# A change to a kernel

A Trainium2 kernel in raw Bass. Each change is traced through the code before it is run; then its result is given, and at the end why.

## The inputs

From the reference program:

~~~python
kernel_name = 'mk_gnn_preln_d2_gnn_r8_89a80f'
~~~

The reference program's inputs, by name, type and shape:

~~~text
x: float32 [6250, 64]
src: int32 [206250]
dst: int32 [206250]
edge_attr_64: float32 [206250, 64]
edge_weight: float32 [206250]
L0_gnn_W1: float32 [128, 64]
L0_gnn_b1: float32 [64]
L0_gnn_W2: float32 [64, 64]
L0_gnn_b2: float32 [64]
L0_gnn_U1: float32 [128, 64]
L0_gnn_c1: float32 [64]
L0_gnn_U2: float32 [64, 64]
L0_gnn_c2: float32 [64]
~~~

## The kernel

This version passes the check below. Parts that the changes do not touch are left out, as marked.

~~~python
from contextlib import ExitStack
import concourse.bass as bass
from concourse import mybir
ALU = mybir.AluOpType
ACT = mybir.ActivationFunctionType
F32 = mybir.dt.float32
I32 = mybir.dt.int32
AX_X = mybir.AxisListType.X
ds = bass.ds
P = 128
D = 64
T = 8
GE = P * T
W = 48
RING = 3
NP = 125
BLK = 5
CN = NP * BLK
BC = BLK * D
FAR = -20000.0
def steps(eng, count, unroll, body):
    assert count % unroll == 0
    for slot in range(unroll):
        body(slot, slot)
    with eng.Fori(1, count // unroll) as turn:
        for slot in range(unroll):
            body(turn * unroll + slot, slot)
def wait_step(eng, sem, g, each=1):
    if not isinstance(g, int) or g >= 0:
        eng.wait_ge(sem, (g + 1) * each)
def build(nc, x, src, dst, edge_attr, edge_weight, w1, b1, w2, b2, u1, c1, u2, c2, out):
    N = x.shape[0]
    E = src.shape[0]
    NB = N // NP
    CHUNKS = NB // BLK
    FULL = E // GE
    GROUPS = FULL + 1
    OVERLAP = FULL * GE - (E - GE)
    HALF_A = GROUPS - 97
    HALF = (HALF_A, GROUPS - HALF_A)
    PARAMETERS = 11
    WINDOWS = -(-N // W)
    assert N == NB * NP and NB == CHUNKS * BLK and CHUNKS % 2 == 0 and FULL % RING == 0
    table1 = nc.dram_tensor("table1", (N, D), F32, kind="Internal").ap()
    table2 = nc.dram_tensor("table2", (N, D), F32, kind="Internal").ap()
    with ExitStack() as ctx:
        def sb(name, shape, dt=F32):
            return ctx.enter_context(nc.sbuf_tensor(name, shape, dt))
        def psum(name, shape):
            return ctx.enter_context(nc.psum_tensor(name, shape, F32))
        def sem(name):
            return ctx.enter_context(nc.semaphore(name))
        x_all = sb("x_all", [NP, NB * D])
        cent = sb("cent", [NP, NB * D])
        row_sum = sb("row_sum", [NP, NB])
        mean = sb("mean", [NP, NB])
        var = sb("var", [NP, NB])
        std = sb("std", [NP, NB])
        rstd = sb("rstd", [NP, NB])
        h_stage = sb("h_stage", [NP, 2, BC])
        row_stage = sb("row_stage", [NP, 2, BC])
        node_cols = sb("node_cols", [P, N])
        hT = node_cols[0:D + 1, :]
        sq = node_cols[0:NP, 0:NB * D]
        acc1 = sb("acc1", [D + 1, N + W])
        late = sb("late", [P, N + W])
        acc2 = late[0:D, :]
        t_stage = sb("t_stage", [D, 2, CN])
        early = late[:, 0:6 * GE].rearrange("g (k h e) -> g k h e", k=3, h=2)
        wgt_g = early[:, 0]
        dst_i = early[:, 1].bitcast(I32)
        src_i = early[:, 2].bitcast(I32)
        key_g = sb("key_g", [P, GE])
        hi = sb("hi", [P, 2])
        lo = sb("lo", [P, 2])
        base = sb("base", [P, 2])
        bad = sb("bad", [P, 2])
        above = sb("above", [P, 2])
        bad_all = sb("bad_all", [P, 1])
        fast_f = sb("fast_f", [P, 1])
        fast_i = sb("fast_i", [P, 1], I32)
        base_row = sb("base_row", [1, GROUPS], I32)
        rel = sb("rel", [P, GROUPS, T])
        idx = sb("idx", [P, GROUPS + RING, T], I32)
        wgt = sb("wgt", [P, GROUPS, T])
        idx_ring = sb("idx_ring", [P, RING, T], I32)
        ea_ring = sb("ea_ring", [P, RING, T * D])
        eaT = sb("eaT", [P, RING, T // 2, P])
        rows = sb("rows", [P, RING, T, D])
        pre = sb("pre", [P, RING, T, D])
        hid = sb("hid", [P, RING, T, D + 1])
        hot = sb("hot", [P, RING, T, W])
        key_now = sb("key_now", [P, RING, T])
        ident = sb("ident", [P, P])
        ones = sb("ones", [P, P])
        iota = sb("iota", [P, W])
# ... lines 97 to 107 left out
        pair = [psum(f"pair{i}", [P, 2, 512]) for i in range(4)]
        def wide(slot):
            return pair[slot][0:D, :, :].rearrange("f b n -> f (b n)")[:, 0:BLK * P].rearrange(
                "f (b n) -> f b n", n=P)
# ... lines 112 to 116 left out
        wgt_loaded = sem("wgt_loaded")
        par_loaded = sem("par_loaded")
        consts_set = sem("consts_set")
        pool_step = sem("pool_step")
        pe_held = sem("pe_held")
        pool_held = sem("pool_held")
        ones_set = sem("ones_set")
        key_made = sem("key_made")
        key_turned = sem("key_turned")
        key_kept = sem("key_kept")
        range_made = sem("range_made")
        bad_made = sem("bad_made")
        bad_summed = sem("bad_summed")
        fast_made = sem("fast_made")
# ... lines 131 to 148 left out
        t1_made = sem("t1_made")
        t1_staged = sem("t1_staged")
        t1_stored = [sem(f"t1_stored{s}") for s in range(2)]
        acc2_set = sem("acc2_set")
        c2_added = sem("c2_added")
        idx_ready = sem("idx_ready")
        gathered = [sem(f"gathered{s}") for s in range(RING)]
# ... lines 156 to 164 left out
        acc_added = sem("acc_added")
        turn_made = sem("turn_made")
        group_done = sem("group_done")
        above_made = sem("above_made")
        bad_counted = sem("bad_counted")
# ... lines 170 to 178 left out
        x1_made = sem("x1_made")
        h2_staged = sem("h2_staged")
        t2_stored = [sem(f"t2_stored{s}") for s in range(2)]
        a_staged = sem("a_staged")
        a_turned = sem("a_turned")
        out_staged = sem("out_staged")
        out_stored = [sem(f"out_stored{s}") for s in range(2)]
        def blocks(dram, c):
            return dram[ds(c * CN, CN), :].rearrange("(b p) f -> p b f", p=NP)
        def chunked(t, c):
            return t[:, ds(c * BC, BC)]
        def by_block(ap):
            return ap.rearrange("p (b f) -> p b f", f=D)
        def spread(ap, n):
            return ap.rearrange("p (b o) -> p b o", o=1).to_broadcast([ap.shape[0], ap.shape[1], n])
        def group_rows(dram, h):
            g0, n = (0, HALF[0]) if h == 0 else (HALF[0], HALF[1] - 1)
            return dram[g0 * GE:(g0 + n) * GE].rearrange("(g e) -> g e", e=GE), n
        def edge_row(g):
            return E - GE if isinstance(g, int) and g == FULL else g * GE
        def gathered_wait(eng, g, slot, before):
            turns = -(-(before - slot) // RING) if before else 0
            if isinstance(g, int):
                eng.wait_ge(gathered[slot], (g // RING + 1 + turns) * 16 * T)
            else:
                eng.wait_ge(gathered[slot], ((g - slot) // RING + 1 + turns) * 16 * T)
        block = ctx.enter_context(nc.Block())
        @block.sync
        def _(sp):
            sp.dma_start(by_block(x_all[:, :]), x.rearrange("(b p) f -> p b f", p=NP)).then_inc(x_loaded, 16)
            def load_groups(tile, dram, loaded):
                for h in range(2):
                    source, n = group_rows(dram, h)
                    sp.dma_start(tile[0:n, h, :], source).then_inc(loaded, 16)
                n = HALF[1] - 1
                sp.dma_start(tile[n:n + 1, 1, :],
                             dram[E - GE:E].rearrange("(o e) -> o e", o=1)).then_inc(loaded, 16)
            load_groups(src_i, src, src_loaded)
            load_groups(dst_i, dst, dst_loaded)
            load_groups(wgt_g, edge_weight, wgt_loaded)
            def load_ea(g, slot):
                wait_step(sp, ea_turned, g - RING)
                rows_of = edge_attr[ds(edge_row(g), GE), :].rearrange("(p t) f -> p (t f)", t=T)
                sp.dma_start(ea_ring[:, slot, :], rows_of).then_inc(ea_loaded[slot], 16)
# ... lines 223 to 228 left out
            def store_t2(c, slot):
                wait_step(sp, h2_staged, c)
                sp.dma_start(blocks(table2, c), by_block(h_stage[:, slot, :])).then_inc(t2_stored[slot], 16)
            steps(sp, CHUNKS, 2, store_t2)
            def store_out(c, slot):
                wait_step(sp, out_staged, c)
                sp.dma_start(blocks(out, c), by_block(row_stage[:, slot, :])).then_inc(out_stored[slot], 16)
            steps(sp, CHUNKS, 2, store_out)
            for s in range(2):
                sp.wait_ge(t1_stored[s], 16 * CHUNKS // 2)
                sp.wait_ge(t2_stored[s], 16 * CHUNKS // 2)
                sp.wait_ge(out_stored[s], 16 * CHUNKS // 2)
        @block.gpsimd
        def _(pool):
# ... lines 243 to 252 left out
            for to, of in ((w1a[:, :], w1[0:D, :]), (w1b2[0:D, 0:D], w1[D:2 * D, :]),
# ... lines 254 to 257 left out
                           (b1_bc[:, :], b1.rearrange("(o f) -> o f", o=1).to_broadcast([NP, D])),
                           (c2_bc[:, :], c2.rearrange("(o f) -> o f", o=1).to_broadcast([NP, D]))):
                pool.dma_start(to, of).then_inc(par_loaded, 16)
            pool.memset(hid[:, :, :, D:D + 1], 1.0).then_inc(consts_set, 1)
            pool.memset(idx[:, GROUPS:, :], 0).then_inc(consts_set, 1)
            pool.memset(acc1[:, :], 0.0).then_inc(consts_set, 1)
            def gather(table, g, slot, used, before, refills):
                wait_step(pool, idx_ready, g + refills)
                wait_step(pool, used, g - RING + before)
                pool.sem_inc(pool_held, 1)
                for t in range(T):
                    pool.indirect_dma_start(
                        out=rows[:, slot, t, :], out_offset=None, in_=table,
                        in_offset=bass.IndirectOffsetOnAxis(ap=idx_ring[:, slot, t:t + 1], axis=0),
                    ).then_inc(gathered[slot], 16)
# ... lines 273 to 277 left out
            gather(table1, FULL, 0, pre_made, 0, 0)
            pool.wait_ge(pre_made, GROUPS)
            for s in range(2):
                pool.wait_ge(t2_stored[s], 16 * CHUNKS // 2)
            steps(pool, FULL, RING, lambda g, slot: gather(table2, g, slot, group_done, GROUPS, GROUPS + RING))
            gather(table2, FULL, 0, group_done, GROUPS, GROUPS + RING)
        @block.scalar
        def _(act):
            def layer_norm(n):
                act.wait_ge(ln_cent, n)
                act.activation(sq[:, :], cent[:, :], ACT.Square).then_inc(ln_sq, 1)
                act.wait_ge(ln_var, n)
                act.activation(std[:, :], var[:, :], ACT.Sqrt, bias=eps[0:NP, :], scale=1.0 / D).then_inc(ln_std, 1)
                act.wait_ge(ln_norm, n)
            def refill_idx(g, slot):
                act.copy(idx_ring[:, slot, :], idx[:, ds(g, 1), :].rearrange("p o t -> p (o t)")
                         if not isinstance(g, int) else idx[:, g, :]).then_inc(idx_ready, 1)
# ... lines 295 to 302 left out
                act.copy(t_stage[:, slot, :].rearrange("f (b n) -> f b n", n=NP),
                         wide(slot)[:, :, 0:NP]).then_inc(hT_staged, 1)
            steps(act, CHUNKS, 2, stage_h)
            act.wait_ge(consts_set, 8)
            act.wait_ge(key_kept, 4)
            for s in range(RING):
                refill_idx(s, s)
# ... lines 310 to 331 left out
            for s in range(RING):
                refill_idx(s, s)
            def pass2(g, slot):
                wait_step(act, group_done, g + GROUPS)
                refill_idx(g + RING, slot)
            steps(act, FULL, RING, pass2)
            act.wait_ge(turn_made, 2)
            def stage_a(c, slot):
                wait_step(act, a_turned, c - 2)
                act.copy(t_stage[:, slot, :], acc2[:, ds(c * CN, CN)]).then_inc(a_staged, 1)
            steps(act, CHUNKS, 2, stage_a)
        @block.tensor
        def _(pe):
# ... lines 345 to 349 left out
            pe.wait_ge(w2_kept, 1)
            pe.matmul(pair[3][0:D + 1, 1, 0:D], w2bT[:, :], u1b[:, :], start=True, stop=True).then_inc(w2u_made, 1)
            pe.wait_ge(w2u_kept, 1)
            def turn(k):
                h = k % 2
                n = HALF[h]
                if k < 4:
                    pe.wait_ge(key_made, k + 1)
                for q in range(2):
                    if 2 * k + q >= 2:
                        pe.wait_ge(key_kept, 2 * k + q - 1)
                    for t in range(4):
                        source = (key_g if k < 4 else wgt_g[:, h, :])[0:n, :].rearrange("g (p t) -> g t p", t=T)[:, 4 * q + t, :]
                        last = pe.transpose(pair[3][:, q, t * P:t * P + n], source, ident[0:n, 0:n])
                    last.then_inc(key_turned, 1)
            for k in range(2):
                turn(k)
            def chunk1(c, slot):
# ... lines 368 to 376 left out
                for b in range(BLK):
                    last = pe.matmul(tall(slot)[:, b * D:(b + 1) * D], t_stage[:, slot, b * NP:(b + 1) * NP],
                                     w1a[:, :], start=True, stop=True)
                last.then_inc(t1_made, 1)
            steps(pe, CHUNKS, 2, chunk1)
            pe.wait_ge(key_kept, 4)
            pe.wait_ge(bad_made, 2)
            pe.matmul(pair[3][:, 0, 0:2], ones[:, :], bad[:, :], start=True, stop=True).then_inc(bad_summed, 1)
            for h in range(2):
                pe.wait_ge(range_made, 3 * 2 + 1 + h)
                pe.transpose(pair[3][0:1, 1, h * P:h * P + HALF[h]], base[0:HALF[h], h:h + 1],
                             ident[0:HALF[h], 0:HALF[h]]).then_inc(base_turned, 1)
            pe.wait_ge(base_made, 1)
            for k in range(2, 4):
                turn(k)
            pe.wait_ge(wgt_loaded, 48)
            for k in range(4, 6):
                turn(k)
            pe.wait_ge(key_kept, 12)
            pe.wait_ge(consts_set, 8)
            pe.wait_ge(fast_made, 2)
            fast = pe.value_load(fast_i[0:1, 0:1], min_val=0, max_val=1)
            def products(g, slot):
                pe.wait_ge(ea_loaded[slot], g // RING * 16 + 16) if isinstance(g, int) else \
                    pe.wait_ge(ea_loaded[slot], (g - slot) // RING * 16 + 16)
                wait_step(pe, eaT_kept, g - RING)
                for a in range(T // 2):
                    last = pe.transpose(pair[slot][:, 0, a * P:(a + 1) * P],
                                        ea_ring[:, slot, a * P:(a + 1) * P], ident[:, :])
                last.then_inc(ea_turned, 1)
                wait_step(pe, eaT_kept, g)
                wait_step(pe, pre_made, g - RING)
                for a in range(T // 2):
                    last = pe.matmul(pair[slot][:, 1, a * P:(a + 1) * P], eaT[:, slot, a, :], w1b2[:, :],
                                     start=True, stop=True)
                last.then_inc(q_made, 1)
            def segment(lhs, slot, bank, m):
                for t in range(T):
                    last = pe.matmul(pair[3][0:m, bank, 0:W], lhs[:, slot, t, 0:m], hot[:, slot, t, :],
                                     start=(t == 0), stop=(t == T - 1))
                return last
            def fast1(g, slot):
                products(g, slot)
                wait_step(pe, hot_made, g)
                wait_step(pe, hid_made, g)
                wait_step(pe, acc_added, g - 1)
                segment(hid, slot, 0, D + 1).then_inc(group_done, 1)
            def fast2(g, slot):
                wait_step(pe, hot_weighed, g)
                gathered_wait(pe, g, slot, GROUPS)
                wait_step(pe, acc_added, g + GROUPS - 1)
                segment(rows, slot, 0, D).then_inc(group_done, 1)
            def slow1(g, slot):
                products(g, slot)
                wait_step(pe, hid_made, g)
                windows(lambda: segment(hid, slot, 0, D + 1), whot_made, g, g)
            def slow2(g, slot):
                gathered_wait(pe, g, slot, GROUPS)
                windows(lambda: segment(rows, slot, 0, D), whot_weighed, g, g + GROUPS)
# ... lines 436 to 450 left out
            def chunk2(c, slot):
# ... lines 452 to 462 left out
                for b in range(BLK):
                    last = pe.matmul(tall(slot)[:, b * D:(b + 1) * D], t_stage[:, slot, b * NP:(b + 1) * NP],
                                     u2_s[:, :], start=True, stop=True)
                last.then_inc(up_made, 1)
            steps(pe, CHUNKS, 2, chunk2)
            with pe.If(fast > 0):
                steps(pe, FULL, RING, fast2)
                fast2(FULL, 0)
            with pe.Else():
                steps(pe, FULL, RING, slow2)
                slow2(FULL, 0)
# ... lines 474 to 483 left out
        def _(dve):
            def layer_norm(n):
                xv, cv = by_block(x_all[:, :]), by_block(cent[:, :])
                dve.tensor_reduce(row_sum[:, :], xv, AX_X, ALU.add).then_inc(ln_sum, 1)
                dve.wait_ge(ln_sum, n)
                dve.tensor_scalar(mean[:, :], row_sum[:, :], 1.0 / D, None, ALU.mult).then_inc(ln_mean, 1)
                dve.wait_ge(ln_mean, n)
                dve.tensor_tensor(cv, xv, spread(mean[:, :], D), ALU.subtract).then_inc(ln_cent, 1)
                dve.wait_ge(ln_sq, n)
                dve.tensor_reduce(var[:, :], by_block(sq[:, :]), AX_X, ALU.add).then_inc(ln_var, 1)
                dve.wait_ge(ln_std, n)
                dve.reciprocal(rstd[:, :], std[:, :]).then_inc(ln_rstd, 1)
                dve.wait_ge(ln_rstd, n)
                dve.tensor_tensor(cv, cv, spread(rstd[:, :], D), ALU.mult).then_inc(ln_norm, 1)
            dve.wait_ge(consts_set, 8)
            dve.wait_ge(x_loaded, 16)
            layer_norm(1)
            dve.wait_ge(w2_turned, 1)
            dve.tensor_copy(w2bT[:, :], pair[3][0:D, 0, 0:D + 1]).then_inc(w2_kept, 1)
            dve.wait_ge(w2u_made, 1)
            dve.tensor_copy(w2u[:, :], pair[3][0:D + 1, 1, 0:D]).then_inc(w2u_kept, 1)
            def keep(k, to):
                h = k % 2
                g0, n = h * HALF[0], HALF[h]
                for q in range(2):
                    dve.wait_ge(key_turned, 2 * k + q + 1)
                    dve.tensor_copy(to[:, g0:g0 + n, 4 * q:4 * q + 4].rearrange("p g t -> p t g"),
                                    pair[3][:, q, :].rearrange("p (t g) -> p t g", g=P)[:, :, 0:n]).then_inc(key_kept, 1)
# ... lines 512 to 540 left out
            for h in range(2):
                n = HALF[h]
                dve.scalar_tensor_tensor(out=bad[0:n, h:h + 1], in0=lo[0:n, h:h + 1], scalar=base[0:n, h:h + 1],
                                         in1=above[0:n, h:h + 1], op0=ALU.is_lt, op1=ALU.add).then_inc(bad_made, 1)
            dve.wait_ge(bad_summed, 1)
            dve.tensor_reduce(bad_all[:, :], pair[3][:, 0, 0:2], AX_X, ALU.add).then_inc(bad_counted, 1)
            dve.wait_ge(bad_counted, 1)
            dve.tensor_scalar(fast_f[:, :], bad_all[:, :], 0.5, None, ALU.is_lt).then_inc(fast_made, 1)
            dve.wait_ge(fast_made, 1)
            dve.tensor_copy(fast_i[:, :], fast_f[:, :]).then_inc(fast_made, 1)
            for h in range(2):
                dve.tensor_tensor(base[0:HALF[h], h:h + 1], base[0:HALF[h], h:h + 1], fast_f[0:HALF[h], :],
# ... lines 553 to 558 left out
            for k in range(2, 4):
                n = HALF[k - 2]
                dve.wait_ge(key_turned, 2 * k)
                made = dve.tensor_scalar(key_g[0:n, :], dst_i[0:n, k - 2, :], base[0:n, k - 2:k - 1], None, ALU.subtract)
                if k == 3:
                    made.then_inc(last_made, 1)
                    dve.wait_ge(last_made, 1)
                    dve.memset(key_g[n - 1:n, 0:OVERLAP], FAR).then_inc(key_made, 1)
                else:
                    made.then_inc(key_made, 1)
                keep(k, rel)
            dve.wait_ge(wgt_loaded, 48)
            for k in range(4, 6):
                keep(k, wgt)
            dve.memset(acc2, 0.0).then_inc(acc2_set, 1)
            dve.tensor_tensor(by_block(x_all[:, :]), by_block(x_all[:, :]),
                              c2_bc[:, :].rearrange("p (o f) -> p o f", o=1).to_broadcast([NP, NB, D]),
                              ALU.add).then_inc(c2_added, 1)
            dve.wait_ge(base_made, 1)
            dve.wait_ge(fast_made, 2)
            dve.wait_ge(consts_set, 8)
            dve.wait_ge(acc2_set, 1)
            fast = dve.value_load(fast_i[0:1, 0:1], min_val=0, max_val=1)
            iota_bc = iota[:, :].rearrange("p (o w) -> p o w", o=1).to_broadcast([P, T, W])
            def over_window(ap):
                return ap.rearrange("p (t o) -> p t o", o=1).to_broadcast([P, T, W])
            def at_group(table, g):
                return table[:, g, :] if isinstance(g, int) else table[:, ds(g, 1), :].rearrange("p o t -> p (o t)")
# ... lines 587 to 592 left out
            def accumulate(acc, m, start, n, done):
                to = acc[:, ds(start, W)]
                dve.tensor_tensor(to, to, pair[3][0:m, 0, 0:W], ALU.add).then_inc(done, 1)
            def fast1(g, slot):
# ... lines 597 to 600 left out
                add_product(g, slot)
                wait_step(dve, group_done, g)
                wait_step(dve, acc_added, g - 1)
                accumulate(acc1, D + 1, start, g, acc_added)
            def fast2(g, slot):
                wait_step(dve, group_done, g - RING + GROUPS)
                dve.tensor_tensor(hot[:, slot, :, :], iota_bc, over_window(at_group(rel, g)),
                                  ALU.is_equal).then_inc(hot_made, 1)
                start = dve.value_load(base_row[0:1, ds(g, 1)], min_val=0, max_val=N)
                wait_step(dve, hot_made, g + GROUPS)
                dve.tensor_tensor(hot[:, slot, :, :], hot[:, slot, :, :], over_window(at_group(wgt, g)),
                                  ALU.mult).then_inc(hot_weighed, 1)
                wait_step(dve, group_done, g + GROUPS)
                wait_step(dve, acc_added, g + GROUPS - 1)
                accumulate(acc2, D, start, g, acc_added)
            def windows(acc, m, g, slot, done, weigh):
                n0 = (g + done) * WINDOWS
                dve.tensor_copy(key_now[:, slot, :], at_group(rel, g)).then_inc(key_moved, 1)
# ... lines 619 to 636 left out
            def slow2(g, slot):
                windows(acc2, D, g, slot, GROUPS, True)
                dve.wait_ge(group_done, g + 1 + GROUPS)
# ... lines 640 to 651 left out
            steps(dve, CHUNKS, 2, chunk2)
            dve.wait_ge(x1_made, CHUNKS)
            layer_norm(2)
            with dve.If(fast > 0):
                steps(dve, FULL, RING, fast2)
                fast2(FULL, 0)
                dve.wait_ge(acc_added, 2 * GROUPS)
            with dve.Else():
                steps(dve, FULL, RING, slow2)
                slow2(FULL, 0)
# ... lines 662 to 669 left out
_INS = ['x', 'src', 'dst', 'edge_attr_64', 'edge_weight', 'L0_gnn_W1', 'L0_gnn_b1', 'L0_gnn_W2', 'L0_gnn_b2',
        'L0_gnn_U1', 'L0_gnn_c1', 'L0_gnn_U2', 'L0_gnn_c2']
def kernel(**inputs):
# ... lines 673 to 678 left out
    for name in _INS:
        a = _np.ascontiguousarray(inputs[name])
        arrays[f"in_{name}_dram"] = a
        args.append(nc.dram_tensor(f"in_{name}_dram", a.shape, _mybir.dt.from_np(a.dtype), kind="ExternalInput").ap())
    shape = _np.asarray(inputs['x']).shape
    args.append(nc.dram_tensor("out_0_dram", shape, _mybir.dt.float32, kind="ExternalOutput").ap())
# ... lines 685 to 688 left out
~~~

## The check

Each version is built for the chip and then run in the instruction-level simulator with its race detector on. The run must end, and the outputs must be finite and agree with the reference within bounds. A version can fail by a data race, a semaphore race, a deadlock, NaN or inf, wrong values, a read of memory that it has not written, or a refusal by the build. The simulator fills memory that was never written with NaN and refuses most reads of bytes that still belong to an earlier tile.

## Change 1, to the kernel above

~~~diff
--- before.py
+++ after.py
@@ -5,7 +5,10 @@
 ACT = mybir.ActivationFunctionType
 F32 = mybir.dt.float32
 I32 = mybir.dt.int32
+BF16 = mybir.dt.bfloat16
+F16 = mybir.dt.float16
 AX_X = mybir.AxisListType.X
+AX_XY = mybir.AxisListType.XY
 ds = bass.ds
 P = 128
 D = 64
@@ -17,6 +20,10 @@
 BLK = 5
 CN = NP * BLK
 BC = BLK * D
+WT = 7
+BATCH = RING * T
+DRING = 4
+PARTS = 3
 FAR = -20000.0
 def steps(eng, count, unroll, body):
     assert count % unroll == 0
@@ -36,10 +43,13 @@
     FULL = E // GE
     GROUPS = FULL + 1
     OVERLAP = FULL * GE - (E - GE)
-    HALF_A = GROUPS - 97
-    HALF = (HALF_A, GROUPS - HALF_A)
+    BATCHES = 32
+    HALF = (GROUPS - RING * BATCHES, RING * BATCHES)
+    NHI = -(-N // P)
+    NLAST = N - (NHI - 1) * P
     PARAMETERS = 11
     WINDOWS = -(-N // W)
+    assert HALF[0] % RING == 1
     assert N == NB * NP and NB == CHUNKS * BLK and CHUNKS % 2 == 0 and FULL % RING == 0
     table1 = nc.dram_tensor("table1", (N, D), F32, kind="Internal").ap()
     table2 = nc.dram_tensor("table2", (N, D), F32, kind="Internal").ap()
@@ -51,7 +61,10 @@
         def sem(name):
             return ctx.enter_context(nc.semaphore(name))
         x_all = sb("x_all", [NP, NB * D])
-        cent = sb("cent", [NP, NB * D])
+        mid = sb("mid", [P, NB * D])
+        cent = mid[0:NP, :]
+        h2 = mid[:, 0:(NHI - 1) * D].rearrange("p (h f) -> p h f", f=D)
+        h2_last = sb("h2_last", [P, D])
         row_sum = sb("row_sum", [NP, NB])
         mean = sb("mean", [NP, NB])
         var = sb("var", [NP, NB])
@@ -59,10 +72,11 @@
         rstd = sb("rstd", [NP, NB])
         h_stage = sb("h_stage", [NP, 2, BC])
         row_stage = sb("row_stage", [NP, 2, BC])
-        node_cols = sb("node_cols", [P, N])
+        nodes = sb("nodes", [P, 2 * N + W])
+        node_cols = nodes[:, 0:N]
         hT = node_cols[0:D + 1, :]
         sq = node_cols[0:NP, 0:NB * D]
-        acc1 = sb("acc1", [D + 1, N + W])
+        acc1 = nodes[0:D + 1, N:]
         late = sb("late", [P, N + W])
         acc2 = late[0:D, :]
         t_stage = sb("t_stage", [D, 2, CN])
@@ -74,7 +88,7 @@
         hi = sb("hi", [P, 2])
         lo = sb("lo", [P, 2])
         base = sb("base", [P, 2])
-        bad = sb("bad", [P, 2])
+        bad = sb("bad", [P, 3])
         above = sb("above", [P, 2])
         bad_all = sb("bad_all", [P, 1])
         fast_f = sb("fast_f", [P, 1])
@@ -84,11 +98,30 @@
         idx = sb("idx", [P, GROUPS + RING, T], I32)
         wgt = sb("wgt", [P, GROUPS, T])
         idx_ring = sb("idx_ring", [P, RING, T], I32)
-        ea_ring = sb("ea_ring", [P, RING, T * D])
-        eaT = sb("eaT", [P, RING, T // 2, P])
+        rings = sb("rings", [P, NHI * BATCH * WT])
+        ea_ring = rings[:, 0:RING * T * D].rearrange("p (s f) -> p s f", s=RING)
+        eaT = rings[:, RING * T * D:2 * RING * T * D].rearrange("p (s a e) -> p s a e", s=RING, e=P)
+        pre = rings[:, 2 * RING * T * D:3 * RING * T * D].rearrange("p (s t f) -> p s t f", s=RING, f=D)
+        hid_end = 3 * RING * T * D + RING * T * (D + 1)
+        hid = rings[:, 3 * RING * T * D:hid_end].rearrange("p (s t f) -> p s t f", s=RING, f=D + 1)
         rows = sb("rows", [P, RING, T, D])
-        pre = sb("pre", [P, RING, T, D])
-        hid = sb("hid", [P, RING, T, D + 1])
+        adjacency = [nodes[:, 0:NHI * BATCH * WT].rearrange("p (h c) -> p h c", h=NHI),
+                     rings[:, :].rearrange("p (h c) -> p h c", h=NHI)]
+        d_key = rings[0:HALF[1], hid_end:hid_end + GE]
+        d_hi = rings[0:HALF[1], hid_end + GE:hid_end + 2 * GE].bitcast(I32)
+        assert hid_end + 2 * GE <= NHI * BATCH * WT
+        t_base = sb("t_base", [HALF[1], T])
+        t_hi = sb("t_hi", [HALF[1], 1])
+        t_lo = sb("t_lo", [HALF[1], 1])
+        t_above = sb("t_above", [HALF[1], 1])
+        tile_row = sb("tile_row", [1, HALF[1], T], I32)
+        tile_key = sb("tile_key", [P, T, HALF[1]])
+        tile_lo = sb("tile_lo", [P, T, HALF[1]])
+        tile_w = sb("tile_w", [P, PARTS, T, HALF[1]])
+        tile_wb = sb("tile_wb", [P, T, HALF[1]], BF16)
+        hot_key = sb("hot_key", [P, DRING, NHI * WT], BF16)
+        hot_lo = sb("hot_lo", [P, DRING, PARTS, P], BF16)
+        iota_key = sb("iota_key", [P, NHI * WT], F16)
         hot = sb("hot", [P, RING, T, W])
         key_now = sb("key_now", [P, RING, T])
         ident = sb("ident", [P, P])
@@ -117,6 +150,19 @@
         wgt_loaded = sem("wgt_loaded")
         par_loaded = sem("par_loaded")
         consts_set = sem("consts_set")
+        t_base_made = sem("t_base_made")
+        t_rel_made = sem("t_rel_made")
+        t_range_made = sem("t_range_made")
+        t_above_made = sem("t_above_made")
+        t_hi_made = sem("t_hi_made")
+        t_lo_made = sem("t_lo_made")
+        w_split = sem("w_split")
+        h2_loaded = sem("h2_loaded")
+        tile_hot = sem("tile_hot")
+        tile_made = sem("tile_made")
+        tile_kept = sem("tile_kept")
+        tile_added = sem("tile_added")
+        applied = sem("applied")
         pool_step = sem("pool_step")
         pe_held = sem("pe_held")
         pool_held = sem("pool_held")
@@ -183,6 +229,8 @@
         a_turned = sem("a_turned")
         out_staged = sem("out_staged")
         out_stored = [sem(f"out_stored{s}") for s in range(2)]
+        def build_bank(i):
+            return pair[i // 2][:, i % 2, 0:NHI * WT]
         def blocks(dram, c):
             return dram[ds(c * CN, CN), :].rearrange("(b p) f -> p b f", p=NP)
         def chunked(t, c):
@@ -191,28 +239,30 @@
             return ap.rearrange("p (b f) -> p b f", f=D)
         def spread(ap, n):
             return ap.rearrange("p (b o) -> p b o", o=1).to_broadcast([ap.shape[0], ap.shape[1], n])
-        def group_rows(dram, h):
-            g0, n = (0, HALF[0]) if h == 0 else (HALF[0], HALF[1] - 1)
-            return dram[g0 * GE:(g0 + n) * GE].rearrange("(g e) -> g e", e=GE), n
-        def edge_row(g):
-            return E - GE if isinstance(g, int) and g == FULL else g * GE
+        def edge_row(place):
+            return E - GE if isinstance(place, int) and place == 0 else (place - 1) * GE
         def gathered_wait(eng, g, slot, before):
             turns = -(-(before - slot) // RING) if before else 0
             if isinstance(g, int):
                 eng.wait_ge(gathered[slot], (g // RING + 1 + turns) * 16 * T)
             else:
                 eng.wait_ge(gathered[slot], ((g - slot) // RING + 1 + turns) * 16 * T)
+        def rest_of_half(eng, body):
+            with eng.Fori(BATCHES, (HALF[0] - 1) // RING) as turn:
+                for slot in range(RING):
+                    body(turn * RING + slot, slot)
+            body(HALF[0] - 1, 0)
         block = ctx.enter_context(nc.Block())
         @block.sync
         def _(sp):
             sp.dma_start(by_block(x_all[:, :]), x.rearrange("(b p) f -> p b f", p=NP)).then_inc(x_loaded, 16)
             def load_groups(tile, dram, loaded):
-                for h in range(2):
-                    source, n = group_rows(dram, h)
-                    sp.dma_start(tile[0:n, h, :], source).then_inc(loaded, 16)
-                n = HALF[1] - 1
-                sp.dma_start(tile[n:n + 1, 1, :],
-                             dram[E - GE:E].rearrange("(o e) -> o e", o=1)).then_inc(loaded, 16)
+                sp.dma_start(tile[0:1, 0, :], dram[E - GE:E].rearrange("(o e) -> o e", o=1)).then_inc(loaded, 16)
+                split = (HALF[0] - 1) * GE
+                sp.dma_start(tile[1:HALF[0], 0, :],
+                             dram[0:split].rearrange("(g e) -> g e", e=GE)).then_inc(loaded, 16)
+                sp.dma_start(tile[0:HALF[1], 1, :],
+                             dram[split:FULL * GE].rearrange("(g e) -> g e", e=GE)).then_inc(loaded, 16)
             load_groups(src_i, src, src_loaded)
             load_groups(dst_i, dst, dst_loaded)
             load_groups(wgt_g, edge_weight, wgt_loaded)
@@ -230,6 +280,10 @@
                 wait_step(sp, h2_staged, c)
                 sp.dma_start(blocks(table2, c), by_block(h_stage[:, slot, :])).then_inc(t2_stored[slot], 16)
             steps(sp, CHUNKS, 2, store_t2)
+            for s in range(2):
+                sp.wait_ge(t2_stored[s], 16 * CHUNKS // 2)
+            sp.dma_start(h2, table2[0:(NHI - 1) * P, :].rearrange("(h p) f -> p h f", p=P)).then_inc(h2_loaded, 16)
+            sp.dma_start(h2_last[0:NLAST, :], table2[(NHI - 1) * P:N, :]).then_inc(h2_loaded, 16)
             def store_out(c, slot):
                 wait_step(sp, out_staged, c)
                 sp.dma_start(blocks(out, c), by_block(row_stage[:, slot, :])).then_inc(out_stored[slot], 16)
@@ -258,6 +312,9 @@
                            (b1_bc[:, :], b1.rearrange("(o f) -> o f", o=1).to_broadcast([NP, D])),
                            (c2_bc[:, :], c2.rearrange("(o f) -> o f", o=1).to_broadcast([NP, D]))):
                 pool.dma_start(to, of).then_inc(par_loaded, 16)
+            pool.iota(iota_key[:, :], [[1, NHI * WT]], base=0, channel_multiplier=0,
+                      allow_small_or_imprecise_dtypes=True).then_inc(consts_set, 1)
+            pool.memset(h2_last[:, :], 0.0).then_inc(consts_set, 1)
             pool.memset(hid[:, :, :, D:D + 1], 1.0).then_inc(consts_set, 1)
             pool.memset(idx[:, GROUPS:, :], 0).then_inc(consts_set, 1)
             pool.memset(acc1[:, :], 0.0).then_inc(consts_set, 1)
@@ -279,8 +336,16 @@
             pool.wait_ge(pre_made, GROUPS)
             for s in range(2):
                 pool.wait_ge(t2_stored[s], 16 * CHUNKS // 2)
-            steps(pool, FULL, RING, lambda g, slot: gather(table2, g, slot, group_done, GROUPS, GROUPS + RING))
-            gather(table2, FULL, 0, group_done, GROUPS, GROUPS + RING)
+            def gather2(g, slot):
+                gather(table2, g, slot, group_done, GROUPS, GROUPS + RING)
+            pool.wait_ge(fast_made, 2)
+            fast = pool.value_load(fast_i[0:1, 0:1], min_val=0, max_val=1)
+            with pool.If(fast > 0):
+                steps(pool, HALF[0] - 1, RING, gather2)
+                gather2(HALF[0] - 1, 0)
+            with pool.Else():
+                steps(pool, FULL, RING, gather2)
+                gather2(FULL, 0)
         @block.scalar
         def _(act):
             def layer_norm(n):
@@ -303,7 +368,7 @@
                 act.copy(t_stage[:, slot, :].rearrange("f (b n) -> f b n", n=NP),
                          wide(slot)[:, :, 0:NP]).then_inc(hT_staged, 1)
             steps(act, CHUNKS, 2, stage_h)
-            act.wait_ge(consts_set, 8)
+            act.wait_ge(consts_set, 10)
             act.wait_ge(key_kept, 4)
             for s in range(RING):
                 refill_idx(s, s)
@@ -334,7 +399,27 @@
             def pass2(g, slot):
                 wait_step(act, group_done, g + GROUPS)
                 refill_idx(g + RING, slot)
-            steps(act, FULL, RING, pass2)
+            def dense_turn(j, b):
+                if not isinstance(j, int):
+                    act.wait_ge(applied, j - 1)
+                for u in range(RING):
+                    for t in range(T):
+                        i = j * BATCH + u * T + t
+                        act.wait_ge(tile_made, i + 1)
+                        c = (u * T + t) * WT
+                        act.copy(adjacency[b][:, :, c:c + WT],
+                                 build_bank(t % DRING).rearrange("p (h w) -> p h w", w=WT)).then_inc(tile_kept, 1)
+                        if t == 3 and (u or not isinstance(j, int) or j):
+                            pass2(j * RING + u - 1, (u - 1) % RING)
+            act.wait_ge(fast_made, 2)
+            fast = act.value_load(fast_i[0:1, 0:1], min_val=0, max_val=1)
+            with act.If(fast > 0):
+                steps(act, BATCHES, 2, dense_turn)
+                pass2(RING * BATCHES - 1, RING - 1)
+                rest_of_half(act, pass2)
+            with act.Else():
+                steps(act, FULL, RING, pass2)
+                pass2(FULL, 0)
             act.wait_ge(turn_made, 2)
             def stage_a(c, slot):
                 wait_step(act, a_turned, c - 2)
@@ -351,16 +436,22 @@
             pe.matmul(pair[3][0:D + 1, 1, 0:D], w2bT[:, :], u1b[:, :], start=True, stop=True).then_inc(w2u_made, 1)
             pe.wait_ge(w2u_kept, 1)
             def turn(k):
-                h = k % 2
+                h = k % 2 if k < 6 else 1
                 n = HALF[h]
-                if k < 4:
-                    pe.wait_ge(key_made, k + 1)
+                if k not in (4, 5, 8):
+                    pe.wait_ge(key_made, k + 1 if k < 4 else k - 1 if k < 8 else k - 2)
                 for q in range(2):
                     if 2 * k + q >= 2:
                         pe.wait_ge(key_kept, 2 * k + q - 1)
-                    for t in range(4):
-                        source = (key_g if k < 4 else wgt_g[:, h, :])[0:n, :].rearrange("g (p t) -> g t p", t=T)[:, 4 * q + t, :]
-                        last = pe.transpose(pair[3][:, q, t * P:t * P + n], source, ident[0:n, 0:n])
+                    for t in range(4 * q, 4 * q + 4):
+                        if k < 6:
+                            of = key_g[0:n, :] if k < 4 else wgt_g[0:n, h, :]
+                            of = of.rearrange("g (p t) -> g t p", t=T)[:, t, :]
+                        elif k < 9:
+                            of = (d_key, key_g[0:n, :], wgt_g[0:n, 1, :])[k - 6][:, t * P:(t + 1) * P]
+                        else:
+                            of = t_base[:, t:t + 1]
+                        last = pe.transpose(pair[3][0:of.shape[1], q, (t % 4) * P:(t % 4) * P + n], of, ident[0:n, 0:n])
                     last.then_inc(key_turned, 1)
             for k in range(2):
                 turn(k)
@@ -380,8 +471,8 @@
                 last.then_inc(t1_made, 1)
             steps(pe, CHUNKS, 2, chunk1)
             pe.wait_ge(key_kept, 4)
-            pe.wait_ge(bad_made, 2)
-            pe.matmul(pair[3][:, 0, 0:2], ones[:, :], bad[:, :], start=True, stop=True).then_inc(bad_summed, 1)
+            pe.wait_ge(bad_made, 3)
+            pe.matmul(pair[3][:, 0, 0:3], ones[:, :], bad[:, :], start=True, stop=True).then_inc(bad_summed, 1)
             for h in range(2):
                 pe.wait_ge(range_made, 3 * 2 + 1 + h)
                 pe.transpose(pair[3][0:1, 1, h * P:h * P + HALF[h]], base[0:HALF[h], h:h + 1],
@@ -392,8 +483,10 @@
             pe.wait_ge(wgt_loaded, 48)
             for k in range(4, 6):
                 turn(k)
-            pe.wait_ge(key_kept, 12)
-            pe.wait_ge(consts_set, 8)
+            for k in range(6, 10):
+                turn(k)
+            pe.wait_ge(key_kept, 20)
+            pe.wait_ge(consts_set, 10)
             pe.wait_ge(fast_made, 2)
             fast = pe.value_load(fast_i[0:1, 0:1], min_val=0, max_val=1)
             def products(g, slot):
@@ -421,11 +514,40 @@
                 wait_step(pe, hid_made, g)
                 wait_step(pe, acc_added, g - 1)
                 segment(hid, slot, 0, D + 1).then_inc(group_done, 1)
-            def fast2(g, slot):
+            def segment2(g, slot, bank):
                 wait_step(pe, hot_weighed, g)
                 gathered_wait(pe, g, slot, GROUPS)
-                wait_step(pe, acc_added, g + GROUPS - 1)
-                segment(rows, slot, 0, D).then_inc(group_done, 1)
+                segment(rows, slot, bank, D).then_inc(group_done, 1)
+            def apply(b, low, high):
+                for hi in range(low, high):
+                    of = h2_last[:, :] if hi == NHI - 1 else h2[:, hi, :]
+                    last = pe.matmul(pair[2][0:D, b % 2, 0:BATCH * WT], of, adjacency[b % 2][:, hi, :],
+                                     start=(hi == 0), stop=(hi == NHI - 1))
+                return last
+            def dense_turn(j, b):
+                first = isinstance(j, int) and j == 0
+                for u in range(RING):
+                    for t in range(T):
+                        i = j * BATCH + u * T + t
+                        pe.wait_ge(tile_hot, i + 1)
+                        wait_step(pe, tile_kept, i - DRING)
+                        for k in range(PARTS):
+                            last = pe.matmul(build_bank(t % DRING), hot_lo[:, t % DRING, k, :],
+                                             hot_key[:, t % DRING, :], start=(k == 0), stop=(k == PARTS - 1))
+                        last.then_inc(tile_made, 1)
+                        if not first:
+                            if u == 0 and t == 0:
+                                pe.wait_ge(tile_kept, j * BATCH)
+                                if isinstance(j, int):
+                                    pe.wait_ge(h2_loaded, 32)
+                                else:
+                                    pe.wait_ge(tile_added, (j - 2) * BATCH)
+                            low = 2 * (u * T + t)
+                            last = apply(1 - b, low, NHI if low == 2 * BATCH - 2 else low + 2)
+                            if low == 2 * BATCH - 2:
+                                last.then_inc(applied, 1)
+                    wait_step(pe, acc_added, j * RING + u - 2 + GROUPS)
+                    segment2(j * RING + u, u, (b * RING + u) % 2)
             def slow1(g, slot):
                 products(g, slot)
                 wait_step(pe, hid_made, g)
@@ -465,9 +587,16 @@
                                      u2_s[:, :], start=True, stop=True)
                 last.then_inc(up_made, 1)
             steps(pe, CHUNKS, 2, chunk2)
+            pe.wait_ge(x1_made, CHUNKS)
             with pe.If(fast > 0):
-                steps(pe, FULL, RING, fast2)
-                fast2(FULL, 0)
+                steps(pe, BATCHES, 2, dense_turn)
+                pe.wait_ge(tile_kept, BATCHES * BATCH)
+                pe.wait_ge(tile_added, (BATCHES - 2) * BATCH)
+                apply(BATCHES - 1, 0, NHI).then_inc(applied, 1)
+                def rest(g, slot):
+                    pe.wait_ge(acc_added, g + GROUPS)
+                    segment2(g, slot, 0)
+                rest_of_half(pe, rest)
             with pe.Else():
                 steps(pe, FULL, RING, slow2)
                 slow2(FULL, 0)
@@ -495,7 +624,7 @@
                 dve.reciprocal(rstd[:, :], std[:, :]).then_inc(ln_rstd, 1)
                 dve.wait_ge(ln_rstd, n)
                 dve.tensor_tensor(cv, cv, spread(rstd[:, :], D), ALU.mult).then_inc(ln_norm, 1)
-            dve.wait_ge(consts_set, 8)
+            dve.wait_ge(consts_set, 10)
             dve.wait_ge(x_loaded, 16)
             layer_norm(1)
             dve.wait_ge(w2_turned, 1)
@@ -542,8 +671,24 @@
                 n = HALF[h]
                 dve.scalar_tensor_tensor(out=bad[0:n, h:h + 1], in0=lo[0:n, h:h + 1], scalar=base[0:n, h:h + 1],
                                          in1=above[0:n, h:h + 1], op0=ALU.is_lt, op1=ALU.add).then_inc(bad_made, 1)
+            n = HALF[1]
+            def tiles(ap):
+                return ap.rearrange("g (t e) -> g t e", t=T)
+            dve.tensor_copy(t_base[:, :], tiles(dst_i[0:n, 1, :])[:, :, 0]).then_inc(t_base_made, 1)
+            dve.wait_ge(t_base_made, 1)
+            dve.tensor_tensor(tiles(d_key), tiles(dst_i[0:n, 1, :]),
+                              t_base[:, :].rearrange("g (t o) -> g t o", o=1).to_broadcast([n, T, P]),
+                              ALU.subtract).then_inc(t_rel_made, 1)
+            dve.wait_ge(t_rel_made, 1)
+            dve.tensor_reduce(t_hi[:, :], d_key, AX_X, ALU.max).then_inc(t_range_made, 1)
+            dve.tensor_reduce(t_lo[:, :], d_key, AX_X, ALU.min).then_inc(t_range_made, 1)
+            dve.wait_ge(t_range_made, 2)
+            dve.tensor_scalar(t_above[:, :], t_hi[:, :], WT - 0.5, None, ALU.is_gt).then_inc(t_above_made, 1)
+            dve.wait_ge(t_above_made, 1)
+            dve.scalar_tensor_tensor(out=bad[0:n, 2:3], in0=t_lo[:, :], scalar=0.0, in1=t_above[:, :],
+                                     op0=ALU.is_lt, op1=ALU.add).then_inc(bad_made, 1)
             dve.wait_ge(bad_summed, 1)
-            dve.tensor_reduce(bad_all[:, :], pair[3][:, 0, 0:2], AX_X, ALU.add).then_inc(bad_counted, 1)
+            dve.tensor_reduce(bad_all[:, :], pair[3][:, 0, 0:3], AX_X, ALU.add).then_inc(bad_counted, 1)
             dve.wait_ge(bad_counted, 1)
             dve.tensor_scalar(fast_f[:, :], bad_all[:, :], 0.5, None, ALU.is_lt).then_inc(fast_made, 1)
             dve.wait_ge(fast_made, 1)
@@ -560,23 +705,53 @@
                 n = HALF[k - 2]
                 dve.wait_ge(key_turned, 2 * k)
                 made = dve.tensor_scalar(key_g[0:n, :], dst_i[0:n, k - 2, :], base[0:n, k - 2:k - 1], None, ALU.subtract)
-                if k == 3:
+                if k == 2:
                     made.then_inc(last_made, 1)
                     dve.wait_ge(last_made, 1)
-                    dve.memset(key_g[n - 1:n, 0:OVERLAP], FAR).then_inc(key_made, 1)
+                    dve.memset(key_g[0:1, 0:OVERLAP], FAR).then_inc(key_made, 1)
                 else:
                     made.then_inc(key_made, 1)
                 keep(k, rel)
             dve.wait_ge(wgt_loaded, 48)
             for k in range(4, 6):
                 keep(k, wgt)
+            n = HALF[1]
+            dve.tensor_scalar(d_hi, src_i[0:n, 1, :], 7, None, ALU.arith_shift_right).then_inc(t_hi_made, 1)
+            dve.wait_ge(t_hi_made, 1)
+            dve.scalar_tensor_tensor(out=d_key, in0=d_hi, scalar=float(WT), in1=d_key, op0=ALU.mult,
+                                     op1=ALU.add).then_inc(key_made, 1)
+            dve.wait_ge(key_made, 5)
+            dve.tensor_scalar(d_hi, src_i[0:n, 1, :], P - 1, None, ALU.bitwise_and).then_inc(t_lo_made, 1)
+            dve.wait_ge(t_lo_made, 1)
+            dve.wait_ge(key_turned, 8)
+            dve.tensor_copy(key_g[0:n, :], d_hi).then_inc(key_made, 1)
+            def keep_tiles(k, to):
+                for q in range(2):
+                    dve.wait_ge(key_turned, 2 * k + q + 1)
+                    dve.tensor_copy(to[:, 4 * q:4 * q + 4, :],
+                                    pair[3][0:to.shape[0], q, :].rearrange("p (t g) -> p t g", g=P)[:, :, 0:n]
+                                    ).then_inc(key_kept, 1)
+            keep_tiles(6, tile_key[:, :, :])
+            keep_tiles(7, tile_lo[:, :, :])
+            keep_tiles(8, tile_w[:, 0, :, :])
+            keep_tiles(9, tile_row[:, :, :].rearrange("o g t -> o t g"))
+            dve.wait_ge(key_kept, 18)
+            for k in range(PARTS - 1):
+                if k:
+                    dve.wait_ge(w_split, 3 * k)
+                dve.tensor_copy(tile_wb[:, :, :], tile_w[:, k, :, :]).then_inc(w_split, 1)
+                dve.wait_ge(w_split, 3 * k + 1)
+                dve.tensor_tensor(tile_w[:, k + 1, :, :], tile_w[:, k, :, :], tile_wb[:, :, :],
+                                  ALU.subtract).then_inc(w_split, 1)
+                dve.wait_ge(w_split, 3 * k + 2)
+                dve.tensor_copy(tile_w[:, k, :, :], tile_wb[:, :, :]).then_inc(w_split, 1)
             dve.memset(acc2, 0.0).then_inc(acc2_set, 1)
             dve.tensor_tensor(by_block(x_all[:, :]), by_block(x_all[:, :]),
                               c2_bc[:, :].rearrange("p (o f) -> p o f", o=1).to_broadcast([NP, NB, D]),
                               ALU.add).then_inc(c2_added, 1)
             dve.wait_ge(base_made, 1)
             dve.wait_ge(fast_made, 2)
-            dve.wait_ge(consts_set, 8)
+            dve.wait_ge(consts_set, 10)
             dve.wait_ge(acc2_set, 1)
             fast = dve.value_load(fast_i[0:1, 0:1], min_val=0, max_val=1)
             iota_bc = iota[:, :].rearrange("p (o w) -> p o w", o=1).to_broadcast([P, T, W])
@@ -602,17 +777,67 @@
                 wait_step(dve, group_done, g)
                 wait_step(dve, acc_added, g - 1)
                 accumulate(acc1, D + 1, start, g, acc_added)
-            def fast2(g, slot):
+            def group_hot(g, slot):
                 wait_step(dve, group_done, g - RING + GROUPS)
                 dve.tensor_tensor(hot[:, slot, :, :], iota_bc, over_window(at_group(rel, g)),
                                   ALU.is_equal).then_inc(hot_made, 1)
-                start = dve.value_load(base_row[0:1, ds(g, 1)], min_val=0, max_val=N)
                 wait_step(dve, hot_made, g + GROUPS)
                 dve.tensor_tensor(hot[:, slot, :, :], hot[:, slot, :, :], over_window(at_group(wgt, g)),
                                   ALU.mult).then_inc(hot_weighed, 1)
+            def add_group(g, bank):
+                start = dve.value_load(base_row[0:1, ds(g, 1)], min_val=0, max_val=N)
                 wait_step(dve, group_done, g + GROUPS)
-                wait_step(dve, acc_added, g + GROUPS - 1)
-                accumulate(acc2, D, start, g, acc_added)
+                wait_step(dve, acc_added, g - 1 + GROUPS)
+                to = acc2[:, ds(start, W)]
+                dve.tensor_tensor(to, to, pair[3][0:D, bank, 0:W], ALU.add).then_inc(acc_added, 1)
+            def tile_bases(place):
+                return nc.values_load_multi_w_load_instructions(
+                    tile_row[0:1, ds(place, 1), :].rearrange("o g t -> o (g t)"),
+                    engines=[mybir.EngineType.DVE], min_val=0, max_val=N)[1]
+            def add_tile(start, i, bank):
+                to = acc2[:, ds(start, WT)]
+                dve.tensor_tensor(to, to, pair[2][0:D, bank, i * WT:(i + 1) * WT], ALU.add).then_inc(tile_added, 1)
+            def dense_turn(j, b):
+                first = isinstance(j, int)
+                for u in range(RING):
+                    g = j * RING + u
+                    group_hot(g, u)
+                    if not first:
+                        starts = tile_bases(g - 2 * RING)
+                        if u == 0:
+                            dve.wait_ge(applied, j - 1)
+                    for t in range(T):
+                        i = j * BATCH + u * T + t
+                        s = t % DRING
+                        wait_step(dve, tile_made, i - DRING)
+                        dve.tensor_scalar(hot_key[:, s, :], iota_key[:, :], tile_key[:, t, ds(g, 1)], None, ALU.is_equal)
+                        for k in range(PARTS):
+                            last = dve.tensor_scalar(hot_lo[:, s, k, :], iota_key[:, 0:P], tile_lo[:, t, ds(g, 1)],
+                                                     tile_w[:, k, t, ds(g, 1)], ALU.is_equal, ALU.mult)
+                        last.then_inc(tile_hot, 1)
+                        if not first:
+                            if t in (0, 4):
+                                dve.wait_ge(acc_added, g - 1 + GROUPS + (t == 4))
+                            if t or u:
+                                dve.wait_ge(tile_added, (j - 2) * BATCH + u * T + t)
+                            elif True:
+                                wait_step(dve, tile_added, (j - 2) * BATCH - 1)
+                            add_tile(starts[t], u * T + t, b)
+                        if t == 3 and not (first and j + u == 0):
+                            if not first:
+                                dve.wait_ge(tile_added, (j - 2) * BATCH + u * T + 4)
+                            add_group(g - 1, (b + u + 1) % 2)
+            def add_batch(b):
+                dve.wait_ge(applied, b + 1)
+                for u in range(RING):
+                    starts = tile_bases(b * RING + u)
+                    for t in range(T):
+                        dve.wait_ge(tile_added, b * BATCH + u * T + t)
+                        add_tile(starts[t], u * T + t, b % 2)
+                dve.wait_ge(tile_added, (b + 1) * BATCH)
+            def rest(g, slot):
+                group_hot(g, slot)
+                add_group(g, 0)
             def windows(acc, m, g, slot, done, weigh):
                 n0 = (g + done) * WINDOWS
                 dve.tensor_copy(key_now[:, slot, :], at_group(rel, g)).then_inc(key_moved, 1)
@@ -653,9 +878,14 @@
             dve.wait_ge(x1_made, CHUNKS)
             layer_norm(2)
             with dve.If(fast > 0):
-                steps(dve, FULL, RING, fast2)
-                fast2(FULL, 0)
-                dve.wait_ge(acc_added, 2 * GROUPS)
+                steps(dve, BATCHES, 2, dense_turn)
+                dve.wait_ge(tile_added, (BATCHES - 2) * BATCH)
+                add_group(RING * BATCHES - 1, 1)
+                dve.wait_ge(acc_added, RING * BATCHES + GROUPS)
+                add_batch(BATCHES - 2)
+                rest_of_half(dve, rest)
+                dve.wait_ge(acc_added, HALF[0] + GROUPS)
+                add_batch(BATCHES - 1)
             with dve.Else():
                 steps(dve, FULL, RING, slow2)
                 slow2(FULL, 0)
~~~

### Trace

1. Hunks in order.
- Constants and dtypes: BF16, F16, `AX_XY`, `WT = 7`, `BATCH = 24`, `DRING = 4`, `PARTS = 3`.
- `HALF` becomes `(GROUPS - 96, 96)`; `NHI`, `NLAST` and an assert are new.
- `cent` becomes a view of `mid`, and `h2` aliases it; `h2_last` is new.
- `node_cols` and `acc1` become views of `nodes`.
- `bad` grows to three columns.
- `ea_ring`, `eaT`, `pre`, `hid`, `d_key` and `d_hi` become views of `rings`; `adjacency` overlays `nodes` and `rings`. Tile buffers `t_*`, `tile_*`, `hot_key`, `hot_lo` and `iota_key` are new.
- Thirteen semaphores are added; `build_bank` uses `pair[0]` and `pair[1]`.
- Edge order: the tail group becomes place 0; `load_groups` is rewritten.
- SP loads `h2` after table2 is stored. Pool sets two more constants and branches on `fast`.
- ACT gets `dense_turn`, and so does PE, with `apply` in `pair[2]`. `turn(k)` is extended to k = 6..9.
- The `bad` sum has three columns, and `consts_set` waits go 8 to 10.
- DVE: tile range test, `d_key`, `keep_tiles`, weight split, `dense_turn`, `add_batch`, `rest`.

2. Sizes. `late[:, 0:6 * GE]` needs N + 48 >= 6144, and N is a multiple of 1250, so N is at least 6250. With N = 6250, NHI = 49, `hid_end` = 4608 + 1560 = 6168, and 6168 + 2048 = 8216 <= 49 * 168 = 8232, so the assert holds. A build bank holds 343 fp32 of 512, and `apply` writes 168 columns, one bank. `h2` takes 3072 of the 3200 columns. The SBUF total cannot be formed, because some `sb` lines are left out.

3. Does the new edge order agree everywhere? Place 0 is `dram[E - GE:E]`, and `edge_row(0)` gives `E - GE`; place p gives `(p - 1) * GE`, matching `tile[1:HALF[0], 0, :]` from `dram[0:split]` and half 1 from `split`. The overlap mask is now `key_g[0:1, 0:OVERLAP]` at k == 2, which is half 0. Three DMAs still make 48 on each load semaphore. Consistent.

4. `consts_set`: two pool increments are added, and the printed waits ask for 10. The earlier constants in lines 243 to 252 are not printed. The printed waits follow the increase.

5. Setup order on PE: `turn(0)`, `turn(1)`, chunk1, the `bad` matmul, base transposes, then turns 2, 3, 4, 5 and the new 6..9. Each turn gives two increments of `key_turned`. The new wait is
`if k not in (4, 5, 8): pe.wait_ge(key_made, k + 1 if k < 4 else k - 1 if k < 8 else k - 2)`.
By hand: k = 0..3 wait 1, 2, 3, 4; k = 6 waits 5; k = 7 waits 6; k = 9 waits 7.

6. Who increments `key_made`, and how often? Printed DVE increments: one for k == 2 (the FAR memset, since `made` there goes to `last_made`), one for k == 3 (`made.then_inc(key_made, 1)`), one at the `d_key` `scalar_tensor_tensor`, one at `dve.tensor_copy(key_g[0:n, :], d_hi)`. The increments serving turns 0 and 1 lie in unprinted lines.
Their number is fixed by printed code: `turn(2)` waits for 3 and must see the k == 2 rewrite of `key_g`, so exactly two precede it; a third would let PE read `key_g` while DVE rewrites it. The added `dve.wait_ge(key_made, 5)` straight after the `d_key` op counts the same way, 2 + 2 + 1. The copy into `key_g` makes 6.

7. Is there a seventh? The source of turn 9 is `t_base[:, t:t + 1]`. Its writer is `dve.tensor_copy(t_base[:, :], ...).then_inc(t_base_made, 1)`, which increments a different semaphore. The later setup ops on DVE increment `key_kept`, `w_split`, `acc2_set` and `c2_added`. No added line on any engine increments `key_made` again. The value stops at 6 and the PE wait asks for 7.

8. Does something release it later? DVE runs `keep_tiles(6)` with `key_turned` 13, 14, `keep_tiles(7)` with 15, 16, and `keep_tiles(8)` with 17, 18. PE supplies those, because turn 6 has 5, turn 7 has 6 and turn 8 needs only `key_kept`. Then `keep_tiles(9, ...)` waits `key_turned` 19, which only turn 9 gives. PE is halted before turn 9's first transpose. DVE therefore never reaches the weight split, `acc2_set` or pass 1. Any increment placed after this point in DVE's program would be unreachable as well. PE never reaches `products`, so `ea_turned` and `group_done` stay still, and ACT, Pool and SP starve behind them. This happens on every schedule and for any input, since it lies before the branch on `fast`. It is a hang.

9. Could a fault come before it? Take the setup ops. `d_hi` is rewritten after `key_made` 5, when its reader has finished. `key_g` is rewritten after `key_turned` 8, so turn 3 has read it. `d_key` and `d_hi` lie past `hid_end`, disjoint from the ring views the pool memset touches. `t_hi` and `t_lo` are waited through `t_range_made` 2, `t_above` through its own semaphore, and PE waits `bad_made` 3. The zero fill of `bad` below the written partitions lies in unprinted lines. No earlier race shows.

10. Operand legality. fp32 transposes go to `pair[3]` with `ident[0:n, 0:n]`; turn 9's output is one partition, `n` = 96 columns at a 128 pitch, inside the bank. Shift and mask act on int32 to int32. `pool.iota` writes F16 in SBUF, and values to 342 are exact. GpSimd gets no PSUM operand; the Trainium skill forbids one.

11. Dense loops, briefly. Tile i reuses bank t % 4 after `tile_kept` i - 3. ACT refills `adjacency[b]` after `applied` >= j - 1, the count that covers batch j - 2. `apply` covers hi 0..45 in pairs and 46..48 at the last tile. At turn j the bank of batch j - 3 is free after `tile_added` (j - 2) * 24. Segment banks alternate as g % 2, and PE waits for `acc_added` of g - 2. These counts agree, but are never reached.

12. Weighing. The wait for `key_made` 7 against six increments is certain and is met during setup. Other risks, an SBUF total close to its limit and unprinted lines, are only possible. The forecast is a hang: PE waits at `turn(9)`, and DVE waits at `keep_tiles(9, ...)`.

Verdict before the run: it deadlocks (chance of passing: 4 in 100).

### Result

The version deadlocked.

~~~text
DeadlockException: Deadlock detected!
simulate(): machine quiescent with 24 timeline(s) still parked — deadlock:
  core 0 I-1819: parked on SemWait { wait: SyncWait { sync_type: semaphore, id: 123, ant_name: Some("key_made"), wait_mode: sem_ge_imm, wait_value: Some(7), wait_reg: None }, receive_overhead_ns: 12 }
  core 0 I-336: parked on SemWait { wait: SyncWait { sync_type: semaphore, id: 154, ant_name: Some("idx_ready"), wait_mode: sem_ge_reg, wait_value: None, wait_reg: Some("Pool_tmp_332") }, receive_overhead_ns: 8 }
  core 0 I-3910: parked on SemWait { wait: SyncWait { sync_type: semaphore, id: 124, ant_name: Some("key_turned"), wait_mode: sem_ge_imm, wait_value: Some(19), wait_reg: None }, receive_overhead_ns: 7 }
  core 0 I-8557: parked on SemWait { wait: SyncWait { sync_type: semaphore, id: 161, ant_name: Some("ea_turned"), wait_mode: sem_ge_reg, wait_value: None, wait_reg: Some("SP_tmp_105") }, receive_overhead_ns: 0 }
[cut]
~~~

## Trying a fix

Steps 5 to 8 of the trace found this. I-1819 waits for `key_made` 7, the `k - 2` of `turn(9)`; I-3910, at `key_turned` 19, is `keep_tiles(9, ...)`. Turn 9 reads only `t_base`, so turn 7's wait for 6 already covers it and the repair drops the extra wait.

~~~diff
--- before.py
+++ after.py
@@ -439,6 +439,6 @@
                 h = k % 2 if k < 6 else 1
                 n = HALF[h]
-                if k not in (4, 5, 8):
-                    pe.wait_ge(key_made, k + 1 if k < 4 else k - 1 if k < 8 else k - 2)
+                if k not in (4, 5, 8, 9):
+                    pe.wait_ge(key_made, k + 1 if k < 4 else k - 1)
                 for q in range(2):
                     if 2 * k + q >= 2:
~~~

`t_base` is written before `t_base_made` 1, which DVE awaits before it makes `key_made` 5 and 6. PE has seen 6 in turn 7, and nothing rewrites `t_base`, so turn 9 reads settled data. It then supplies `key_turned` 19 and 20. No space or count is added. The risk is a fault in the dense loops, which never ran; their printed counts for `tile_added`, `applied` and `acc_added` agree, so a pass is likely. Chance of passing: 83 in 100.

The patched version passed the check.

The pass confirms that the wait for a seventh `key_made` was the fault and that the program behind it ends with values inside the bounds in the simulator. Which branch on `fast` that run took is not printed, so the pass does not by itself show that the dense loops ran. The patched version was not run on a chip. The patch cures the fault: it drops a wait that nothing could meet and adds no order. It gives up no overlap and no part of the change.

## Why change 1 failed

A wait for at least a count above the last value that its semaphore reaches never passes; the rule comes from the code and the message. The Trainium skill's page on debugging hangs names unsatisfiable semaphore waits as a cause, so a chip would hang too; not run.

Before the change, `if k < 4:` limited these waits to `k + 1`, so to 1 up to 4, and `key_made` had four increments to match.

The trace in hindsight. The forecast was right. Steps 5 to 7 decided it: six increments of `key_made` against a wait for 7. Step 8's DVE wait for `key_turned` 19 is the one printed in the message.

The figure of two early increments rests on left-out lines, but `turn(2)` and `dve.wait_ge(key_made, 5)` pin it, and the message agrees. The origin of the earlier constants (step 4) and the zero fill of `bad` (step 9) were left open on unprinted lines, and step 2 left the SBUF total open. The pass of the patched version answers those for the check only. It bears out step 11's counts only if that run took the branch with `fast > 0`, which is not printed.

To carry over. When a computed wait threshold is extended to new loop values, evaluate it for each value and count the increments that really exist, noting whether each new source's writer increments that semaphore or a different one.
